# Split of the constant loads into two semaphores, an earlier theta preparation, a reordered last feed-forward tail, and filler matmuls between the dependent TensorE steps

A Trainium2 kernel in raw Bass, reviewed for correctness before it was run.

## The reference

~~~python
import numpy as np
import jax
import jax.numpy as jnp
def _softmax(x, axis=-1):
    return jax.nn.softmax(x, axis=axis)
def _gelu(x):
    return jax.nn.gelu(x, approximate=True)
def _silu(x):
    return jax.nn.silu(x)
def _sigmoid(x):
    return jax.nn.sigmoid(x)
def _layernorm(x, axis=-1, eps=1e-05):
    m = jnp.mean(x, axis=axis, keepdims=True)
    v = jnp.var(x, axis=axis, keepdims=True)
    return (x - m) / jnp.sqrt(v + eps)
def _scatter_add(tgt, idx, src, axis=0):
    return tgt.at[idx].add(src)
def _segment_sum(src, seg, n):
    return jax.ops.segment_sum(src, seg, n)
kernel_name = 'mk_seq_postln_d2_jaxref_r8_17c5dd'
def setup_inputs(seed: int=0):
    np.random.seed(seed)
    _w = jnp.asarray
    def _L0_attn_setup():
        import jax, jax.numpy as jnp
        import numpy as np
        D_MODEL = 128
        Q_HEADS = 16
        KV_HEADS = 4
        HEAD_DIM = D_MODEL // Q_HEADS
        KV_DIM = HEAD_DIM * KV_HEADS
        GROUPS = Q_HEADS // KV_HEADS
        LN_EPS = 1e-05
        NEG_INF = -10000000000.0
        key = jax.random.key(seed)
        ks = jax.random.split(key, 6)
        b, n = (2, 256)
        def xavier(k, fan_in, fan_out):
            limit = np.sqrt(6.0 / (fan_in + fan_out)).astype(np.float32)
            return jax.random.uniform(k, (fan_in, fan_out), jnp.float32, -limit, limit)
        return {'x': jax.random.normal(ks[0], (b, n, D_MODEL), jnp.float32), 'Wq': xavier(ks[1], D_MODEL, D_MODEL), 'bq': jnp.zeros((D_MODEL,), jnp.float32), 'Wk': xavier(ks[2], D_MODEL, KV_DIM), 'bk': jnp.zeros((KV_DIM,), jnp.float32), 'Wv': xavier(ks[3], D_MODEL, KV_DIM), 'bv': jnp.zeros((KV_DIM,), jnp.float32), 'ln_g': jnp.ones((D_MODEL,), jnp.float32), 'ln_b': jnp.zeros((D_MODEL,), jnp.float32), 'Wo': xavier(ks[4], D_MODEL, D_MODEL), 'bo': jnp.zeros((D_MODEL,), jnp.float32)}
    _L0_attn_in = _L0_attn_setup()
    def _L0_ffn_setup():
        import jax, jax.numpy as jnp
        import numpy as np
        B, S, D = (2, 256, 128)
        E, H, K = (8, 704, 2)
        N_RESERVED = 4
        key = jax.random.key(seed)
        ks = jax.random.split(key, 5)
        scale = 0.02
        x = jax.random.normal(ks[0], (B, S, D), dtype=jnp.float32)
        gate_w = jax.random.normal(ks[1], (E, D), dtype=jnp.float32) * scale
        w1 = jax.random.normal(ks[2], (E, D, H), dtype=jnp.float32) * scale
        w3 = jax.random.normal(ks[3], (E, D, H), dtype=jnp.float32) * scale
        w2 = jax.random.normal(ks[4], (E, H, D), dtype=jnp.float32) * scale
        return {'x': x, 'gate_w': gate_w, 'w1': w1, 'w2': w2, 'w3': w3}
    _L0_ffn_in = _L0_ffn_setup()
    def _L1_attn_setup():
        import jax, jax.numpy as jnp
        import numpy as np
        import math
        D_MODEL = 128
        D_QUERY = 64
        key = jax.random.key(seed)
        k1, k2, k3, k4 = jax.random.split(key, 4)
        X = jax.random.normal(k1, (4, 512, D_MODEL), dtype=jnp.float32)
        Wq = jax.random.normal(k2, (D_MODEL, D_QUERY), dtype=jnp.float32) * (1.0 / math.sqrt(D_MODEL))
        Wk = jax.random.normal(k3, (D_MODEL, D_QUERY), dtype=jnp.float32) * (1.0 / math.sqrt(D_MODEL))
        Wv = jax.random.normal(k4, (D_MODEL, D_MODEL), dtype=jnp.float32) * (1.0 / math.sqrt(D_MODEL))
        return {'X': X, 'Wq': Wq, 'Wk': Wk, 'Wv': Wv}
    _L1_attn_in = _L1_attn_setup()
    def _L1_ffn_setup():
        import jax, jax.numpy as jnp
        import numpy as np
        B, S, D_MODEL, D_FF = (4, 256, 128, 512)
        def _quantum_transform(hidden, theta, w_real, w_imag):
            imag = w_imag * jnp.sin(theta + hidden * 0.1)
            quantum_phase = jnp.cos(theta) * w_real + jnp.sin(theta) * w_imag
            return hidden + quantum_phase * imag * 0.1
        key = jax.random.key(seed)
        ks = jax.random.split(key, 8)
        return {'x': jax.random.normal(ks[0], (B, S, D_MODEL), dtype=jnp.float32), 'W1': jax.random.normal(ks[1], (D_MODEL, D_FF), dtype=jnp.float32) * (1.0 / np.sqrt(D_MODEL)), 'b1': jnp.zeros((D_FF,), dtype=jnp.float32), 'quantum_phases': jax.random.normal(ks[2], (D_FF,), dtype=jnp.float32) * (2.0 * np.pi), 'quantum_weights_real': jax.random.normal(ks[3], (D_FF,), dtype=jnp.float32) * 0.1, 'quantum_weights_imag': jax.random.normal(ks[4], (D_FF,), dtype=jnp.float32) * 0.1, 'W2': jax.random.normal(ks[5], (D_FF, D_MODEL), dtype=jnp.float32) * (1.0 / np.sqrt(D_FF)), 'b2': jnp.zeros((D_MODEL,), dtype=jnp.float32)}
    _L1_ffn_in = _L1_ffn_setup()
    _d = {'L0_attn_x': _L0_attn_in['x'], 'L0_attn_Wq': _L0_attn_in['Wq'], 'L0_attn_bq': _L0_attn_in['bq'], 'L0_attn_Wk': _L0_attn_in['Wk'], 'L0_attn_bk': _L0_attn_in['bk'], 'L0_attn_Wv': _L0_attn_in['Wv'], 'L0_attn_bv': _L0_attn_in['bv'], 'L0_attn_ln_g': _L0_attn_in['ln_g'], 'L0_attn_ln_b': _L0_attn_in['ln_b'], 'L0_attn_Wo': _L0_attn_in['Wo'], 'L0_attn_bo': _L0_attn_in['bo'], 'L0_ffn_gate_w': _L0_ffn_in['gate_w'], 'L0_ffn_w1': _L0_ffn_in['w1'], 'L0_ffn_w2': _L0_ffn_in['w2'], 'L0_ffn_w3': _L0_ffn_in['w3'], 'L1_attn_Wq': _L1_attn_in['Wq'], 'L1_attn_Wk': _L1_attn_in['Wk'], 'L1_attn_Wv': _L1_attn_in['Wv'], 'L1_ffn_W1': _L1_ffn_in['W1'], 'L1_ffn_b1': _L1_ffn_in['b1'], 'L1_ffn_quantum_phases': _L1_ffn_in['quantum_phases'], 'L1_ffn_quantum_weights_real': _L1_ffn_in['quantum_weights_real'], 'L1_ffn_quantum_weights_imag': _L1_ffn_in['quantum_weights_imag'], 'L1_ffn_W2': _L1_ffn_in['W2'], 'L1_ffn_b2': _L1_ffn_in['b2']}
    _x0 = _d['L0_attn_x']
    _d['L0_attn_x'] = jax.random.normal(jax.random.fold_in(jax.random.key(seed), 1), (4, 512, 128), dtype=_x0.dtype)
    del _x0
    return _d
def reference(L0_attn_x, L0_attn_Wq, L0_attn_bq, L0_attn_Wk, L0_attn_bk, L0_attn_Wv, L0_attn_bv, L0_attn_ln_g, L0_attn_ln_b, L0_attn_Wo, L0_attn_bo, L0_ffn_gate_w, L0_ffn_w1, L0_ffn_w2, L0_ffn_w3, L1_attn_Wq, L1_attn_Wk, L1_attn_Wv, L1_ffn_W1, L1_ffn_b1, L1_ffn_quantum_phases, L1_ffn_quantum_weights_real, L1_ffn_quantum_weights_imag, L1_ffn_W2, L1_ffn_b2):
    def _L0_attn_ref(x, Wq, bq, Wk, bk, Wv, bv, ln_g, ln_b, Wo, bo):
        import jax, jax.numpy as jnp
        import numpy as np
        D_MODEL = 128
        Q_HEADS = 16
        KV_HEADS = 4
        HEAD_DIM = D_MODEL // Q_HEADS
        KV_DIM = HEAD_DIM * KV_HEADS
        GROUPS = Q_HEADS // KV_HEADS
        LN_EPS = 1e-05
        NEG_INF = -10000000000.0
        b, n, _ = x.shape
        q = x @ Wq + bq
        k = x @ Wk + bk
        v = x @ Wv + bv
        q = q.reshape(b, n, GROUPS, KV_HEADS, HEAD_DIM)
        q = jnp.transpose(q, (0, 2, 3, 1, 4))
        k = k.reshape(b, n, KV_HEADS, HEAD_DIM)
        v = v.reshape(b, n, KV_HEADS, HEAD_DIM)
        scale = jnp.asarray(HEAD_DIM ** 0.5, q.dtype)
        q = q / scale
        attn_logits = jnp.einsum('bghnd,bmhd->bghnm', q, k)
        causal = jnp.tril(jnp.ones((n, n), dtype=bool))
        attn_logits = jnp.where(causal[None, None, None, :, :], attn_logits, NEG_INF)
        attn = jax.nn.softmax(attn_logits, axis=-1)
        out = jnp.einsum('bghnm,bmhd->bghnd', attn, v)
        out = jnp.transpose(out, (0, 3, 1, 2, 4)).reshape(b, n, D_MODEL)
        mu = jnp.mean(out, axis=-1, keepdims=True)
        var = jnp.var(out, axis=-1, keepdims=True)
        out = (out - mu) * jax.lax.rsqrt(var + LN_EPS) * ln_g + ln_b
        out = out @ Wo + bo
        return out
    def _L0_ffn_ref(x, gate_w, w1, w2, w3):
        import jax, jax.numpy as jnp
        import numpy as np
        B, S, D = (2, 256, 128)
        E, H, K = (8, 704, 2)
        N_RESERVED = 4
        b, s, d = x.shape
        T = b * s
        xf = x.reshape(T, d)
        logits = xf @ gate_w.T
        expert_ids = jnp.arange(E)
        logits = jnp.where(expert_ids[None, :] >= E - N_RESERVED, -jnp.inf, logits)
        weights = jax.nn.softmax(logits, axis=-1)
        top_w, top_idx = jax.lax.top_k(weights, K)
        top_w = top_w / jnp.sum(top_w, axis=-1, keepdims=True)
        cw = jnp.zeros((T, E), dtype=x.dtype).at[jnp.arange(T)[:, None], top_idx].add(top_w)
        h = jax.nn.silu(jnp.einsum('td,edh->teh', xf, w1)) * jnp.einsum('td,edh->teh', xf, w3)
        y = jnp.einsum('teh,ehd->ted', h, w2)
        out = jnp.einsum('te,ted->td', cw, y)
        return out.reshape(b, s, d)
    def _L1_attn_ref(X, Wq, Wk, Wv):
        import jax, jax.numpy as jnp
        import numpy as np
        import math
        D_MODEL = 128
        D_QUERY = 64
        B, T, _ = X.shape
        Q = X @ Wq
        K = X @ Wk
        V = X @ Wv
        scores = jnp.einsum('btd,bsd->bts', Q, K)
        causal = jnp.tril(jnp.ones((T, T), dtype=bool))
        scores = jnp.where(causal[None, :, :], scores, -jnp.inf)
        attn = jax.nn.softmax(scores / math.sqrt(D_QUERY), axis=2)
        return attn @ V
    def _L1_ffn_ref(x, W1, b1, quantum_phases, quantum_weights_real, quantum_weights_imag, W2, b2):
        import jax, jax.numpy as jnp
        import numpy as np
        B, S, D_MODEL, D_FF = (4, 256, 128, 512)
        def _quantum_transform(hidden, theta, w_real, w_imag):
            imag = w_imag * jnp.sin(theta + hidden * 0.1)
            quantum_phase = jnp.cos(theta) * w_real + jnp.sin(theta) * w_imag
            return hidden + quantum_phase * imag * 0.1
        hidden = jnp.einsum('bsd,df->bsf', x, W1) + b1
        q = _quantum_transform(hidden, quantum_phases, quantum_weights_real, quantum_weights_imag)
        act = jax.nn.relu(q)
        return jnp.einsum('bsf,fd->bsd', act, W2) + b2
    x = L0_attn_x
    x = _layernorm(x + _L0_attn_ref(x, L0_attn_Wq, L0_attn_bq, L0_attn_Wk, L0_attn_bk, L0_attn_Wv, L0_attn_bv, L0_attn_ln_g, L0_attn_ln_b, L0_attn_Wo, L0_attn_bo), axis=-1)
    x = _layernorm(x + _L0_ffn_ref(x, L0_ffn_gate_w, L0_ffn_w1, L0_ffn_w2, L0_ffn_w3), axis=-1)
    x = _layernorm(x + _L1_attn_ref(x, L1_attn_Wq, L1_attn_Wk, L1_attn_Wv), axis=-1)
    x = _layernorm(x + _L1_ffn_ref(x, L1_ffn_W1, L1_ffn_b1, L1_ffn_quantum_phases, L1_ffn_quantum_weights_real, L1_ffn_quantum_weights_imag, L1_ffn_W2, L1_ffn_b2), axis=-1)
    return x
_drawn_inputs = setup_inputs
def setup_inputs(seed=0):
    import zlib
    import numpy as np
    out = dict(_drawn_inputs(seed))
    spreads = {'L0_attn_bq': (0.0, 0.1),
     'L0_attn_bk': (0.0, 2.0),
     'L0_attn_bv': (0.0, 0.1),
     'L0_attn_ln_g': (1.0, 0.2),
     'L0_attn_ln_b': (0.0, 0.1),
     'L0_attn_bo': (0.0, 0.1),
     'L1_ffn_b1': (0.0, 0.1),
     'L1_ffn_b2': (0.0, 0.1)}
    factors = {'L0_ffn_gate_w': 8.0,
     'L0_ffn_w1': 6.137,
     'L0_ffn_w2': 6.175,
     'L0_ffn_w3': 6.101,
     'L1_ffn_quantum_phases': 8.0,
     'L1_ffn_quantum_weights_real': 34.26,
     'L1_ffn_quantum_weights_imag': 8.0}
    for name, (base, spread) in spreads.items():
        noise = np.random.default_rng([zlib.crc32(name.encode()), seed]).standard_normal(out[name].shape)
        drawn = base * np.exp(spread * noise) if base else spread * noise
        out[name] = jnp.asarray(drawn.astype(out[name].dtype))
    for name, factor in factors.items():
        out[name] = (out[name] * factor).astype(out[name].dtype)
    return out
~~~

## The kernel before

This version passed the check below.

Parts that the change does not touch are left out, as marked.

~~~python
from contextlib import ExitStack
import numpy as np
import concourse.bass as bass
from concourse import mybir
FP32 = mybir.dt.float32
FP32R = mybir.dt.float32r
BF16 = mybir.dt.bfloat16
I32 = mybir.dt.int32
ALU = mybir.AluOpType
ACT = mybir.ActivationFunctionType
AX = mybir.AxisListType
P = 128
B, S, D = 4, 512, 128
NT = S // P
H, G, HD = 4, 4, 8
NH = H * G
KV = H * HD
PARTS = 3
TERMS = PARTS * PARTS
ROWS = 96
E, FF0 = 4, 704
FULL = FF0 // P
TAIL = FF0 - FULL * P
NM = E * FF0 // P
DQ = 64
FF1 = 512
NF = FF1 // P
EPS = 1e-5
NEG = -1e30
SCALE0 = float(HD) ** -0.5
SCALE1 = float(DQ) ** -0.5
TWO_PI = 2.0 * np.pi
PI_C1 = 6.28125
PI_C2 = float(np.float32(TWO_PI - PI_C1))
TURN = float(np.nextafter(np.float32(TWO_PI), np.float32(0)))
ROUND = 1.5 * 2.0 ** 23
RSQRT_SEED = float(0x5F3759DF)
MAX_GROUPS = [(qt, h0, hn) for qt, hn in ((0, 4), (1, 2), (2, 1), (3, 1)) for h0 in range(0, NH, hn)]
UNITS = [[(0, h, 0, 0), (3, h, 512, 384), (1, h, 640, 128)] for h in range(H)]
UNITS.append([(2, h, 256 * h, 256) for h in range(H)])
NU = len(UNITS)
PLACE = {(kb, h): (u, col, q0) for u, unit in enumerate(UNITS) for kb, h, col, q0 in unit}
DOWN_BANKS = (5, 6, 7, 4)
W3_BANKS = [(1, 3)[m % 2] if m < 4 else (3, 6, 1)[m % 3] for m in range(NM)]
W3_BEFORE = [max([k for k in range(m) if W3_BANKS[k] == W3_BANKS[m]], default=None) for m in range(NM)]
GROUPS1 = [(0, 2), (2, 1), (3, 1)]
NB1 = len(GROUPS1)
EXPERT_TILES = [[FULL * e + j for j in range(FULL)] + [E * FULL + e // 2] for e in range(E)]
W_TURNS = 10
N_FRONT = 39
N_BACK = 57
X1, S1, T1, V1, A1 = (6, 8, 10), (11, 12, 17), (14, 15, 19), (15, 16, 19), (12, 13, 18)
DOWN_EARLY = 12
LN_STAGES = 14
X3_EARLY = 5
OUT_AT = 14
DOWN_AT = [(n + 1) * 44 // DOWN_EARLY - 2 for n in range(DOWN_EARLY)]
N_VEC = 4 * NF + E + 4
def tiles_of(dst, src):
    pairs = [(dst[:, 0:E * FULL, :].rearrange("p (e n) c -> p e (n c)", e=E), src[:, :, 0:FULL * P])]
    for m in range(E // 2):
        pairs.append((dst[:, E * FULL + m, :].rearrange("p (e c) -> p e c", e=2),
                      src[:, 2 * m:2 * m + 2, FULL * P:FF0]))
    return pairs
class Chain:
# ... lines 66 to 77 left out
    def end(self):
        assert self.n == self.per, (self.n, self.per)
def build(nc, x, Wq0, bq0, Wk0, bk0, Wv0, bv0, ln_g, ln_b, Wo0, bo0, gate_w, w1, w2, w3,
          Wq1, Wk1, Wv1, fW1, fb1, theta, w_real, w_imag, fW2, fb2, out):
    ctx = ExitStack()
    with ctx:
        def sb(name, shape, dt=FP32):
            return ctx.enter_context(nc.sbuf_tensor(name, shape, dt))
        def sem(name):
            return ctx.enter_context(nc.semaphore(name))
# ... lines 88 to 161 left out
        den1 = sb("den1", [P, 2, NT])
        x3 = sb("x3", [P, NT, D])
        actT = uT
        y = sb("y", [P, NT, D])
        xT = y[:].rearrange("p t d -> p (t d)")
        carry = sb("carry", [P, 1 + G * NU])
        stats = [sb(f"stats{n}", [P, NT, 6]) for n in range(2)]
        mv = [sb(f"mv{n}", [P, NT, 2]) for n in range(2)]
        ln_s = [sb(f"ln_s{n}", [P, 4, NT]) for n in range(2)]
        ps = ctx.enter_context(nc.psum_tensor("ps", [P, 8, 512], FP32))
        q_scr = nc.dram_tensor("q_scr", (PARTS, HD, NH, S), BF16, kind="Internal").ap()
        k_scr = nc.dram_tensor("k_scr", (PARTS, HD, H, S), BF16, kind="Internal").ap()
        w_in = sem("w_in")
        w_up_in = sem("w_up_in")
        w_down_in = sem("w_down_in")
        w_pool = sem("w_pool")
        w_zero = sem("w_zero")
        w_dve = sem("w_dve")
        w_act = sem("w_act")
        w_hi = sem("w_hi")
        w_lo = sem("w_lo")
        w_pe = sem("w_pe")
        x_in = sem("x_in")
        x_res = sem("x_res")
        qk_out = sem("qk_out")
# ... lines 187 to 244 left out
        dve_x3lo = sem("dve_x3lo")
        dve_ang = sem("dve_ang")
        dve_act = sem("dve_act")
        dve_y = sem("dve_y")
        ch1 = sem("ch1")
        NG = len(MAX_GROUPS)
        NQ = G * NU
        block = ctx.enter_context(nc.Block())
        x_v = x.rearrange("b (t p) d -> b p t d", p=P)
        out_v = out.rearrange("b (t p) d -> b p t d", p=P)
        def row(ap, n):
            return ap.rearrange("(a n) -> a n", a=1).to_broadcast([P, n])
        N_SMALL = 23
        Z_DOWN, Z_CONST = 2, 8
        def first(b):
            return isinstance(b, int) and b == 0
        @block.sync
        def _(sp):
            loads = []
            def load(dst, src):
                loads.append(sp.dma_start(dst, src).then_inc(w_in, 16))
            def load_x(b):
                if not first(b):
                    sp.wait_ge(x_res, 1 * b)
                sp.dma_start(xin[:], x_v[bass.ds(b, 1)].rearrange("a p t d -> p (a t) d")).then_inc(x_in, 16)
            def restack(b):
                for n, (scr, parts) in enumerate(((q_scr, qparts), (k_scr, kparts))):
                    sp.wait_ge(dve_qk, 2 * b + 1 + n)
                    for a in range(PARTS):
                        sp.dma_start(scr[a].rearrange("d h n -> h d n"), parts[:, a, :]).then_inc(qk_out, 16)
                sp.wait_ge(qk_out, 16 * 2 * PARTS * (b + 1))
                for a in range(PARTS):
                    rows = slice(PARTS * HD * a, PARTS * HD * (a + 1))
                    sp.dma_start(qstack[rows], q_scr[a].rearrange("d h n -> d (h n)").unsqueeze(0)
                                 .to_broadcast([PARTS, HD, NH * S])).then_inc(qk_in, 16)
                sp.dma_start(kstack[0:TERMS * HD], k_scr.rearrange("c d h n -> (c d) (h n)").unsqueeze(0)
                             .to_broadcast([PARTS, PARTS * HD, H * S])).then_inc(qk_in, 16)
            def restack_max(b):
                sp.wait_ge(dve_mrow, 2 * b + 2)
                for a in range(PARTS):
                    sp.dma_start(qstack[ROWS + a:ROWS + a + 1], mparts[:, a, :]).then_inc(m_in, 16)
            def store(b):
                sp.wait_ge(dve_y, 1 * b + 1)
                sp.dma_start(out_v[bass.ds(b, 1)].rearrange("a p t d -> p (a t) d"), y[:]).then_inc(y_out, 16)
            load_x(0)
            sp.wait_ge(w_pool, 1)
            for n, v in enumerate((theta, w_real, w_imag, fb1)):
                load(vec_rows[NF * n:NF * (n + 1), :], v.rearrange("(f p) -> f p", p=P))
            load(vec_rows[4 * NF:4 * NF + E, :], gate_w[0:E, :])
            for n, v in enumerate((bq0, ln_g, ln_b, bk0)):
                k = 4 * NF + E + n
                load(vec_rows[k:k + 1, 0:v.shape[0]], v.rearrange("(a n) -> a n", a=1))
            load(wq0[:], Wq0)
            load(wk0[:], Wk0)
            load(wv0[:], Wv0)
            load(bv_r[:], row(bv0, KV))
            load(bo_r[:], row(bo0, D))
            load(wo0[:], Wo0)
            load(f1[:], fW1)
            load(b2_r[:], row(fb2, D))
            load(wv1[:], Wv1)
            for half in range(2):
                load(wq1[:, half, :], Wq1)
                load(wk1[:, half, :], Wk1)
            load(f2[:], fW2.rearrange("(f p) d -> p f d", p=P))
            assert len(loads) == N_SMALL, len(loads)
            sp.dma_start(stage[:, 0], w1[0:E].rearrange("e d n -> d e n")).then_inc(w_up_in, 16)
            sp.dma_start(stage[:, 1], w3[0:E].rearrange("e d n -> d e n")).then_inc(w_up_in, 16)
            sp.wait_ge(w_zero, 2)
            restack(0)
            sp.wait_ge(w_pool, Z_DOWN)
            for e in range(E):
                n0 = e * (FULL + 1)
                sp.dma_start(down[:, n0:n0 + FULL, :],
                             w2[e, 0:FULL * P, :].rearrange("(j p) d -> p j d", p=P)).then_inc(w_down_in, 16)
                p0 = TAIL * (e % 2)
                sp.dma_start(down[p0:p0 + TAIL, n0 + FULL, :], w2[e, FULL * P:, :]).then_inc(w_down_in, 16)
            def element(b, more):
                if more:
                    load_x(b + 1)
                restack_max(b)
                if more:
                    restack(b + 1)
            element(0, True)
            with sp.Fori(1, B - 1) as b:
                element(b, True)
                store(b - 1)
            element(B - 1, False)
            store(B - 2)
            store(B - 1)
            sp.wait_ge(y_out, 16 * B + 1)
        @block.gpsimd
        def _(pool):
            gp = nc.gpsimd
            gp.memset(vec_rows[:], 0.0).then_inc(w_pool, 1)
            gp.memset(down[:, FULL::FULL + 1, :], 0.0).then_inc(w_pool, 1)
            pool.wait_ge(w_pool, 1)
# ... lines 342 to 354 left out
            pool.wait_ge(w_pool, 4)
            gp.tensor_copy(ident_h[:], ident[:]).then_inc(w_pool, 1)
            gp.memset(warm[:, 2:3], 0.0).then_inc(y_out, 1)
            def residual_x(b):
# ... lines 359 to 380 left out
            def residual_x3(b):
                pool.wait_ge(pe_x3, 1 * b + 1)
                gp.tensor_tensor(x3[:], x3[:], b2_r[:].unsqueeze(1).to_broadcast([P, NT, D]),
                                 ALU.add).then_inc(pool_x3, 1)
            pool.wait_ge(w_in, 16 * N_SMALL)
            residual_x(0)
            for n, (hi, lo) in enumerate(zip(up_hi, up_lo)):
# ... lines 388 to 403 left out
        def _(act):
            sc = nc.scalar
            def xT_out(b):
                act.wait_ge(pe_proj, 4 * b + 1)
                if not (isinstance(b, int) and b < 3):
                    act.wait_ge(y_out, 16 * (b - 2) + 1)
                sc.activation(xT, ps[:, 0, :], ACT.Copy).then_inc(act_xT, 1)
            def load_table(func, n):
                sc.activation(warm[:, n:n + 1], ident[:, 0:1], func)
            def part(b, which, a):
                dst, src, bias = ((qparts, ps[:, 1, :], bq_c), (kparts, ps[0:KV, 2, :], bk_c[0:KV]))[which]
                if a == 0:
                    act.wait_ge(pe_proj, 4 * b + 2 + which)
                    if which == 0 and not first(b):
                        act.wait_ge(qk_out, 16 * 2 * PARTS * b)
                    sc.activation(dst[:, a, :], src, ACT.Identity, bias=bias).then_inc(act_part, 1)
                else:
                    act.wait_ge(dve_part, 3 * b + 1 + which)
                    sc.activation(dst[:, a, :], rest[which], ACT.Copy).then_inc(act_part, 1)
            def exps(b, n):
                g, u = n // NU, n % NU
                act.wait_ge(pe_unit, NQ * b + n + 1)
                if n == 0 and first(b):
                    act.wait_ge(w_lo, 7)
                if g < 2:
                    if u == 0 and not first(b):
                        act.wait_ge(pe_down, NT * b)
                else:
                    act.wait_ge(pe_av, G * b + g - 1)
                pair = 2 * (n % 2)
                sc.activation(probs[:, g % 2, u, :].rearrange("p (a n) -> p a n", a=2),
                              ps[:, pair:pair + 2, :], ACT.Exp, scale=SCALE0).then_inc(act_exp, 1)
            def zT_out(b):
                act.wait_ge(pe_tail, 4 * b + 1)
                sc.activation(zT[:], ps[:, 7, :], ACT.Identity, bias=lnb_c,
                              scale=lng_c).then_inc(act_zT, 1)
            def x1T_out(b):
                act.wait_ge(pe_tail, 4 * b + 3)
                if not first(b):
                    act.wait_ge(pe_up, 2 * NM * b)
                sc.activation(x1_hi[:], ps[:, 7, :], ACT.Copy).then_inc(act_x1T, 1)
                act.wait_ge(dve_x1lo, 1 * b + 1)
                sc.activation(x1T[:], ps[:, 7, :], ACT.Copy).then_inc(act_x1T, 1)
            def gate_tanh(b):
                act.wait_ge(dve_lg, 2 * b + 2)
                sc.activation(lgx[:, 3], lgx[:, 2], ACT.Tanh).then_inc(act_gate, 1)
            def silus(b, m):
                act.wait_ge(pe_up, 2 * NM * b + 2 * m + 1)
                if not (first(b) and m < 3):
                    act.wait_ge(dve_hid, NM * b + m - 2)
                sc.activation(silu[:, m % 3, :], ps[:, 2 * (m % 2), :], ACT.Silu).then_inc(act_silu, 1)
            def qk1_out(b):
                act.wait_ge(pe_x2, 4 * b + 2)
                sc.activation(q1[:], ps[:, 6, :], ACT.Copy).then_inc(act_qk1, 1)
                act.wait_ge(pe_x2, 4 * b + 3)
                sc.activation(k1a[:], ps[:, 5, :], ACT.Copy).then_inc(act_qk1, 1)
            def exp1(b, n):
                t0, nt = GROUPS1[n]
                act.wait_ge(dve_m1, NB1 * b + n + 1)
                if n == 2:
                    act.wait_ge(pe_pT, NB1 * b + 1)
                col = 0
                for t in range(t0, t0 + nt):
                    w = (t + 1) * P
                    last = sc.activation(prob1[n][:, col:col + w], ps[:, 5 + n % 2, col:col + w], ACT.Exp,
                                         bias=nmax1[:, 1, t:t + 1], scale=SCALE1,
                                         accum_out=den1[:, 0, t:t + 1])
                    col += w
                last.then_inc(act_p1, 1)
            def x3_out(b):
                act.wait_ge(pe_x3, 1 * b + 1)
                sc.activation(x3_hi[:], ps[:, 6, :], ACT.Copy).then_inc(act_x3, 1)
            def hidden1_out(b, f):
                act.wait_ge(pe_h1, NF * b + f + 1)
                sc.activation(actT[:, f, :], ps[:, 5 + f % 2, :], ACT.Identity, bias=fb1_c[:, f:f + 1])
                sc.activation(ang[:, f, :], ps[:, 5 + f % 2, :], ACT.Identity, bias=th[:, 0, f:f + 1],
                              scale=0.1 / TWO_PI).then_inc(act_h1, 1)
            def sines(b, f):
                act.wait_ge(dve_ang, NF * b + f + 1)
                sc.activation(ang[:, f, :], ang[:, f, :], ACT.Sin, scale=TURN).then_inc(act_sin, 1)
            def rectify(b, f):
                act.wait_ge(dve_act, NF * b + f + 1)
                sc.activation(actT[:, f, :], actT[:, f, :], ACT.Relu).then_inc(act_relu, 1)
            xT_out(0)
            act.wait_ge(w_dve, 1)
            for a in range(2):
                for which in range(2):
                    part(0, which, a)
            act.wait_ge(w_up_in, 32)
            for n, hi in enumerate(up_hi):
                for dst, src in tiles_of(hi, stage[:, n]):
                    sc.activation(dst, src, ACT.Copy).then_inc(w_hi, 1)
            sc.activation(f1_hi[:], f1[:], ACT.Copy).then_inc(w_hi, 1)
            act.wait_ge(w_dve, W_TURNS)
            sc.activation(th[:, 4:6, :], th[:, 2:4, :], ACT.Sin, scale=TURN).then_inc(w_act, 1)
            def element(b, more, back):
                prev = b - 1
                for n in range(NQ):
                    exps(b, n)
                    if back and n == X1[1]:
                        qk1_out(prev)
                    for k in range(NB1):
                        if back and A1[k] == n:
                            exp1(prev, k)
                if more:
                    xT_out(b + 1)
                    part(b + 1, 0, 0)
                    part(b + 1, 1, 0)
                zT_out(b)
                load_table(ACT.Silu, 0)
                if back:
                    x3_out(prev)
# ... lines 516 to 518 left out
                if back:
                    hidden1_out(prev, 0)
                x1T_out(b)
                if back:
                    hidden1_out(prev, 1)
                for m in range(NM):
                    if more and m in (1, 2):
                        act.wait_ge(dve_qk, 2 * b + 2 + m)
                    silus(b, m)
                    if back and m in (0, 1):
                        hidden1_out(prev, m + 2)
                    if back and m == 3:
                        for f in range(NF):
                            sines(prev, f)
                    if back and 6 <= m < 10:
                        rectify(prev, m - 6)
                    if m == 6:
                        gate_tanh(b)
                load_table(ACT.Exp, 1)
            element(0, True, False)
            with act.Fori(1, B - 1) as b:
                element(b, True, True)
            element(B - 1, False, True)
            last = B - 1
            qk1_out(last)
            for n in range(NB1):
                exp1(last, n)
            x3_out(last)
            hidden1_out(last, 0)
            hidden1_out(last, 1)
            for f in range(NF):
                sines(last, f)
                rectify(last, f)
                if f + 2 < NF:
                    hidden1_out(last, f + 2)
        @block.tensor
        def _(pe):
            mm, tr = nc.tensor.matmul, nc.tensor.transpose
            def split3(dst, hi, lo, vhi, vlo):
                mm(dst, hi, vhi, start=True, stop=False)
                mm(dst, hi, vlo, start=False, stop=False)
                return mm(dst, lo, vhi, start=False, stop=True)
            def cols(t):
                return slice(t * P, (t + 1) * P)
            def project(b):
                pe.wait_ge(x_in, 16 * b + 16)
                for t in range(NT):
                    last = tr(ps[:, 0, cols(t)], xin[:, t, :], ident[:])
                last.then_inc(pe_proj, 1)
            def project_qk(b):
                pe.wait_ge(act_xT, 1 * b + 1)
                mm(ps[:, 1, :], wq0[:], xT, start=True, stop=True).then_inc(pe_proj, 1)
                mm(ps[0:KV, 2, :], wk0[:], xT, start=True, stop=True).then_inc(pe_proj, 1)
            def project_v(b):
                for t in range(NT):
                    last = mm(ps[:, 3, KV * t:KV * (t + 1)], xT[:, cols(t)], wv0[:], start=True, stop=True)
                last.then_inc(pe_proj, 1)
            def scores_for_max(b, j):
                qt, h0, hn = MAX_GROUPS[j]
                n, bank = (qt + 1) * P, j % 4
                if j == 0:
                    pe.wait_ge(qk_in, 16 * (PARTS + 1) * (b + 1))
                if j >= 4:
                    pe.wait_ge(dve_max, NG * b + j - 3)
                elif j in (0, 2) and not first(b):
                    pe.wait_ge(dve_hid, NM * b - 1 + j // 2)
                for k in range(hn):
                    dst = ps[:, bank, k * n:(k + 1) * n]
                    mm(dst, qstack[0:ROWS, h0 + k, cols(qt)], kstack[0:ROWS, (h0 + k) % H, 0:n],
                       start=True, stop=False)
                    last = mm(dst[:, qt * P:n], ident_h[:], future_h[:, 0, :], start=False, stop=True)
                last.then_inc(pe_max, 1)
            def transpose_max(b):
                pe.wait_ge(dve_max, NG * (b + 1))
                for t in range(NT):
                    last = tr(ps[0:NH, 0, cols(t)], negmax[:, t, :], ident[:])
                last.then_inc(pe_mrow, 1)
            def exact_unit(b, n):
                g, u = n // NU, n % NU
                pair = 2 * (n % 2)
                if n == 0:
                    pe.wait_ge(m_in, 16 * PARTS * (b + 1))
                if n >= 2:
                    pe.wait_ge(act_exp, NQ * b + n - 1)
# ... lines 603 to 676 left out
            def project1(b, k):
# ... lines 678 to 682 left out
                elif k == 1:
                    pe.wait_ge(dve_x2T, 1 * b + 1)
                    mm(ps[:, 6, :], wq1[:].rearrange("p a d -> p (a d)"), x2T[:], start=True, stop=True).then_inc(pe_x2, 1)
                    mm(ps[:, 5, :], wk1[:].rearrange("p a d -> p (a d)"), x2T[:], start=True, stop=True).then_inc(pe_x2, 1)
                else:
                    pe.wait_ge(dve_q1, 1 * b + 1)
# ... lines 689 to 714 left out
            def values1(b, n):
# ... lines 716 to 718 left out
                for t in range(t0, t0 + nt):
                    for kb in range(t + 1):
                        last = mm(ps[:, 5 + n % 2, cols(t - t0)], probT1[n][:, cols(k)], v1[:, kb, :],
                                  start=(kb == 0), stop=(kb == t))
                        k += 1
                last.then_inc(pe_av1, 1)
            def transpose_x3(b):
                pe.wait_ge(dve_x3, 1 * b + 1)
                for t in range(NT):
                    last = tr(ps[:, 6, cols(t)], x3[:, t, :], ident[:])
                last.then_inc(pe_x3, 1)
            def hidden1(b, f):
                if f == 0:
                    pe.wait_ge(dve_x3lo, 1 * b + 1)
                if f >= 2:
                    pe.wait_ge(act_h1, NF * b + f - 1)
                split3(ps[:, 5 + f % 2, :], f1_hi[:, cols(f)], f1_lo[:, cols(f)],
                       x3_hi[:], x3_lo[:]).then_inc(pe_h1, 1)
            def output1(b, f):
                if f == 0:
                    pe.wait_ge(act_h1, NF * b + 3)
                pe.wait_ge(act_relu, NF * b + f + 1)
                for t in range(NT):
                    last = mm(ps[:, 5, cols(t)], actT[:, f, cols(t)], f2[:, f, :], start=(f == 0 and t == 0),
                              stop=(f == NF - 1), skip_group_check=True)
                if f == NF - 1:
                    last.then_inc(pe_y, 1)
            pe.wait_ge(w_pool, Z_CONST)
            pe.wait_ge(w_in, 16 * N_SMALL)
            tr(ps[:, 5, 0:N_VEC], vec_rows[:], ident[0:N_VEC, 0:N_VEC]).then_inc(w_pe, 1)
            project(0)
            project_qk(0)
            project_v(0)
            def element(b, more, back):
                prev = b - 1
                chunk = 0
                for j in range(NG):
                    scores_for_max(b, j)
                    if back and j in DOWN_AT:
                        experts_down(prev, chunk // E, chunk % E)
                        chunk += 1
                transpose_max(b)
                while back and chunk < NT * E:
                    experts_down(prev, chunk // E, chunk % E)
                    chunk += 1
                for n in range(NQ):
                    exact_unit(b, n)
                    for step, at in ((project1, X1), (scores1, S1), (transpose_p1, T1), (values1, V1)):
                        for k in range(len(at)):
                            if back and at[k] == n:
                                step(prev, k)
                    if n > NU and 1 <= n % NU <= 3:
                        values(b, n // NU - 1, n % NU - 1)
                for k in range(3):
                    values(b, G - 1, k)
                for t in range(NT):
                    transpose_o(b, t)
                if more:
                    project(b + 1)
                    project_qk(b + 1)
                transpose_z(b)
                project_out(b)
                if back:
                    transpose_x3(prev)
                if more:
                    project_v(b + 1)
                if back:
                    hidden1(prev, 0)
                    hidden1(prev, 1)
                transpose_x1(b)
                if first(b):
                    pe.wait_ge(w_lo, 7)
                for m in range(NM):
                    experts_up(b, m, more)
                    if m == 1:
                        gate(b)
                        if back:
                            hidden1(prev, 2)
                            hidden1(prev, 3)
                    if back and 9 <= m < 13:
                        output1(prev, m - 9)
                if first(b):
                    pe.wait_ge(w_down_in, 16 * 2 * E)
            element(0, True, False)
            with pe.Fori(1, B - 1) as b:
                element(b, True, True)
            element(B - 1, False, True)
            for chunk in range(NT * E):
                experts_down(B - 1, chunk // E, chunk % E)
# ... lines 808 to 819 left out
        def _(dve):
# ... lines 821 to 823 left out
            def per_tile(ap):
                return ap.unsqueeze(2).to_broadcast([P, NT, D])
            def layer_norm(chain, n, src, dst, done, stages=range(LN_STAGES)):
                s = ln_s[n]
                for k in stages:
# ... lines 829 to 854 left out
                    else:
                        for t in range(NT):
                            last = ve.tensor_scalar(dst[:, t, :], src[:, t, :], mv[n][:, t, 0:1],
                                                    s[:, 1, t:t + 1], ALU.subtract, ALU.mult)
                        last.then_inc(done, 1)
            def part_rest(b, which, a):
                dst, src, bias = ((qparts, ps[:, 1, :], bq_c), (kparts, ps[0:KV, 2, :], bk_c[0:KV]))[which]
# ... lines 862 to 866 left out
                else:
                    ve.tensor_tensor(dst[:, 2, :], work, dst[:, 1, :], ALU.subtract).then_inc(dve_qk, 1)
            def values_in(b):
                dve.wait_ge(pe_proj, 4 * b + 4)
# ... lines 871 to 876 left out
            def maxima(b, j):
# ... lines 878 to 882 left out
                ve.tensor_reduce(negmax[:, qt, h0:h0 + hn],
                                 ps[:, j % 4, 0:hn * n].rearrange("p (h n) -> p h n", h=hn),
                                 axis=AX.X, op=ALU.max, negate=True).then_inc(dve_max, 1)
            def max_parts(b):
                dve.wait_ge(pe_mrow, 1 * b + 1)
                if not first(b):
                    dve.wait_ge(m_in, 16 * PARTS * b)
                front.link(ve.tensor_copy(mparts[:, 0, :], ps[0:NH, 0, :]))
                ve.tensor_tensor(mrow[:], ps[0:NH, 0, :], mparts[:, 0, :], ALU.subtract).then_inc(dve_mrow, 1)
# ... lines 892 to 1030 left out
            def x3_lower(b):
                dve.wait_ge(act_x3, 1 * b + 1)
                ve.tensor_tensor(x3_lo[:], ps[:, 6, :], x3_hi[:].bitcast(FP32), ALU.subtract).then_inc(dve_x3lo, 1)
            def angle(b, f, k):
                a = ang[:, f, :]
                if k == 0:
                    dve.wait_ge(act_h1, NF * b + f + 1)
                    if f:
                        dve.wait_ge(dve_ang, NF * b + f)
                    back.mark(ve.tensor_scalar(ang_n[:], a, ROUND, ROUND, ALU.add, ALU.subtract))
                else:
                    back.wait()
                    ve.tensor_tensor(a, a, ang_n[:], ALU.subtract).then_inc(dve_ang, 1)
            def activate(b, f):
                dve.wait_ge(act_sin, NF * b + f + 1)
                ve.scalar_tensor_tensor(actT[:, f, :], ang[:, f, :], th[:, 1, f:f + 1],
                                        actT[:, f, :], ALU.mult, ALU.add).then_inc(dve_act, 1)
            def norm_out(b, k):
# ... lines 1049 to 1055 left out
                if k == LN_STAGES - 1:
                    back.end()
            def prepare():
                k = [1]
                def step(ins):
                    k[0] += 1
                    ins.then_inc(w_dve, 1)
                    dve.wait_ge(w_dve, k[0])
                step(ve.tensor_scalar(th[:, 6, :], theta_c, 1.0 / TWO_PI, None, ALU.mult))
                step(ve.tensor_scalar(th[:, 6, :], th[:, 6, :], ROUND, ROUND, ALU.add, ALU.subtract))
                step(ve.scalar_tensor_tensor(th[:, 7, :], th[:, 6, :], -PI_C1, theta_c, ALU.mult, ALU.add))
                step(ve.scalar_tensor_tensor(th[:, 7, :], th[:, 6, :], -PI_C2, th[:, 7, :], ALU.mult, ALU.add))
                step(ve.tensor_scalar(th[:, 7, :], th[:, 7, :], 1.0 / TWO_PI, 0.5, ALU.mult, ALU.min))
                step(ve.tensor_scalar(th[:, 2, :], th[:, 7, :], -0.5, None, ALU.max))
                step(ve.tensor_scalar(th[:, 7, :], th[:, 2, :], 0.25, None, ALU.add))
                step(ve.tensor_scalar(th[:, 6, :], th[:, 7, :], ROUND, ROUND, ALU.add, ALU.subtract))
                step(ve.tensor_tensor(th[:, 3, :], th[:, 7, :], th[:, 6, :], ALU.subtract))
                assert k[0] == W_TURNS
                dve.wait_ge(w_act, 1)
                step(ve.tensor_tensor(th[:, 6, :], th[:, 5, :], w_real_c, ALU.mult))
                step(ve.tensor_tensor(th[:, 7, :], th[:, 4, :], w_imag_c, ALU.mult))
                step(ve.tensor_tensor(th[:, 6, :], th[:, 6, :], th[:, 7, :], ALU.add))
                step(ve.scalar_tensor_tensor(th[:, 0, :], fb1_c, 0.1 / TWO_PI, th[:, 2, :], ALU.mult, ALU.add))
                step(ve.scalar_tensor_tensor(th[:, 1, :], th[:, 6, :], 0.1, w_imag_c, ALU.mult, ALU.mult))
            ve.memset(qstack[64:P].rearrange("p h n -> p (h n)").bitcast(FP32), 0.0)
            ve.memset(kstack[64:P].rearrange("p h n -> p (h n)").bitcast(FP32), 0.0).then_inc(w_zero, 1)
            dve.wait_ge(w_zero, 1)
            ve.memset(kstack[ROWS:ROWS + PARTS], 1.0).then_inc(w_zero, 1)
            dve.wait_ge(w_in, 16 * N_SMALL)
            dve.wait_ge(w_pe, 1)
            ve.tensor_copy(vecs[:], ps[:, 5, 0:N_VEC]).then_inc(w_dve, 1)
            dve.wait_ge(w_dve, 1)
            part_rest(0, 0, 1)
            part_rest(0, 1, 1)
            part_rest(0, 0, 2)
            values_in(0)
            part_rest(0, 1, 2)
            def element(b, more, has_back):
                prev = b - 1
                front.begin(b)
                for j in range(NG):
                    maxima(b, j)
                max_parts(b)
                if first(b):
                    prepare()
                if has_back:
                    mix(prev, (0, 1))
                    mix(prev, (2, 3))
                    norm_x2(prev)
                    x2T_out(prev)
                    qk_halves1(prev)
                uT_out(b, 0)
                if has_back:
                    v1_out(prev)
                    maximum1(prev, 0)
                    maximum1(prev, 1)
                    probs_out1(prev, 0)
# ... lines 1113 to 1149 left out
                for m in range(NM):
# ... lines 1151 to 1164 left out
                    if has_back and OUT_AT <= m < OUT_AT + LN_STAGES // 2:
                        norm_out(prev, 2 * (m - OUT_AT))
                        norm_out(prev, 2 * (m - OUT_AT) + 1)
            element(0, True, False)
            with dve.Fori(1, B - 1) as b:
                element(b, True, True)
            element(B - 1, False, True)
            last_b = B - 1
            mix(last_b, (0, 1))
            mix(last_b, (2, 3))
            norm_x2(last_b)
            x2T_out(last_b)
            qk_halves1(last_b)
            v1_out(last_b)
            for k in (0, 2):
                for step in (maximum1, probs_out1, attend1):
                    for n in range(k, min(k + 2, NB1)):
                        step(last_b, n)
            for k in range(LN_STAGES):
                norm_x3(last_b, k)
            x3_lower(last_b)
            for f in (0, 1):
                for k in range(2):
                    angle(last_b, f, k)
            for f in range(NF):
                activate(last_b, f)
                if f + 2 < NF:
                    for k in range(2):
                        angle(last_b, f + 2, k)
            for k in range(LN_STAGES):
                norm_out(last_b, k)
_INS = ['L0_attn_x', 'L0_attn_Wq', 'L0_attn_bq', 'L0_attn_Wk', 'L0_attn_bk', 'L0_attn_Wv', 'L0_attn_bv',
        'L0_attn_ln_g', 'L0_attn_ln_b', 'L0_attn_Wo', 'L0_attn_bo', 'L0_ffn_gate_w', 'L0_ffn_w1', 'L0_ffn_w2',
        'L0_ffn_w3', 'L1_attn_Wq', 'L1_attn_Wk', 'L1_attn_Wv', 'L1_ffn_W1', 'L1_ffn_b1',
        'L1_ffn_quantum_phases', 'L1_ffn_quantum_weights_real', 'L1_ffn_quantum_weights_imag', 'L1_ffn_W2',
        'L1_ffn_b2']
def kernel(**inputs):
    import concourse.bacc as _bacc
    from concourse.bass_utils import run_bass_kernel_spmd as _run
    nc = _bacc.Bacc("TRN2", target_bir_lowering=False, num_devices=1)
    arrays, args = {}, []
    for name in _INS:
        a = np.ascontiguousarray(inputs[name])
        arrays[f"in_{name}"] = a
        args.append(nc.dram_tensor(f"in_{name}", a.shape, mybir.dt.from_np(a.dtype), kind="ExternalInput").ap())
    args.append(nc.dram_tensor("out_0", (B, S, D), FP32, kind="ExternalOutput").ap())
# ... lines 1211 to 1214 left out
~~~

## The change

The start-up is shortened. The 13 loads that the first projection and `vecs` need signal `w_first`, the other 10 signal `w_in`, and the large `w1`/`w3` loads are issued between the two groups. `prepare()` moves into the prologue, and its `Sin`, already before the exponentials, moves ahead of ACT's `w_up_in` wait. In the last feed-forward, angles, sines and activations are software-pipelined over the four feature blocks. `keep_clock` issues throw-away identity matmuls into idle PSUM bank 0 wherever TensorE would wait in the serial tail, so that its clock stays at the high rate.

~~~diff
--- before.py
+++ after.py
@@ -49,8 +49,9 @@
 W_TURNS = 10
 N_FRONT = 39
 N_BACK = 57
 X1, S1, T1, V1, A1 = (6, 8, 10), (11, 12, 17), (14, 15, 19), (15, 16, 19), (12, 13, 18)
+FILL = (8, 3, 4, 6)
 DOWN_EARLY = 12
 LN_STAGES = 14
 X3_EARLY = 5
 OUT_AT = 14
@@ -170,8 +171,9 @@
         ln_s = [sb(f"ln_s{n}", [P, 4, NT]) for n in range(2)]
         ps = ctx.enter_context(nc.psum_tensor("ps", [P, 8, 512], FP32))
         q_scr = nc.dram_tensor("q_scr", (PARTS, HD, NH, S), BF16, kind="Internal").ap()
         k_scr = nc.dram_tensor("k_scr", (PARTS, HD, H, S), BF16, kind="Internal").ap()
+        w_first = sem("w_first")
         w_in = sem("w_in")
         w_up_in = sem("w_up_in")
         w_down_in = sem("w_down_in")
         w_pool = sem("w_pool")
@@ -253,17 +255,16 @@
         x_v = x.rearrange("b (t p) d -> b p t d", p=P)
         out_v = out.rearrange("b (t p) d -> b p t d", p=P)
         def row(ap, n):
             return ap.rearrange("(a n) -> a n", a=1).to_broadcast([P, n])
-        N_SMALL = 23
+        N_FIRST, N_SMALL = 13, 10
         Z_DOWN, Z_CONST = 2, 8
         def first(b):
             return isinstance(b, int) and b == 0
         @block.sync
         def _(sp):
-            loads = []
-            def load(dst, src):
-                loads.append(sp.dma_start(dst, src).then_inc(w_in, 16))
+            def load(dst, src, done=w_in):
+                sp.dma_start(dst, src).then_inc(done, 16)
             def load_x(b):
                 if not first(b):
                     sp.wait_ge(x_res, 1 * b)
                 sp.dma_start(xin[:], x_v[bass.ds(b, 1)].rearrange("a p t d -> p (a t) d")).then_inc(x_in, 16)
@@ -288,17 +289,19 @@
                 sp.dma_start(out_v[bass.ds(b, 1)].rearrange("a p t d -> p (a t) d"), y[:]).then_inc(y_out, 16)
             load_x(0)
             sp.wait_ge(w_pool, 1)
             for n, v in enumerate((theta, w_real, w_imag, fb1)):
-                load(vec_rows[NF * n:NF * (n + 1), :], v.rearrange("(f p) -> f p", p=P))
-            load(vec_rows[4 * NF:4 * NF + E, :], gate_w[0:E, :])
+                load(vec_rows[NF * n:NF * (n + 1), :], v.rearrange("(f p) -> f p", p=P), w_first)
+            load(vec_rows[4 * NF:4 * NF + E, :], gate_w[0:E, :], w_first)
             for n, v in enumerate((bq0, ln_g, ln_b, bk0)):
                 k = 4 * NF + E + n
-                load(vec_rows[k:k + 1, 0:v.shape[0]], v.rearrange("(a n) -> a n", a=1))
-            load(wq0[:], Wq0)
-            load(wk0[:], Wk0)
-            load(wv0[:], Wv0)
-            load(bv_r[:], row(bv0, KV))
+                load(vec_rows[k:k + 1, 0:v.shape[0]], v.rearrange("(a n) -> a n", a=1), w_first)
+            load(wq0[:], Wq0, w_first)
+            load(wk0[:], Wk0, w_first)
+            load(wv0[:], Wv0, w_first)
+            load(bv_r[:], row(bv0, KV), w_first)
+            for w, src in enumerate((w1, w3)):
+                sp.dma_start(stage[:, w], src[0:E].rearrange("e d n -> d e n")).then_inc(w_up_in, 16)
             load(bo_r[:], row(bo0, D))
             load(wo0[:], Wo0)
             load(f1[:], fW1)
             load(b2_r[:], row(fb2, D))
@@ -306,11 +309,8 @@
             for half in range(2):
                 load(wq1[:, half, :], Wq1)
                 load(wk1[:, half, :], Wk1)
             load(f2[:], fW2.rearrange("(f p) d -> p f d", p=P))
-            assert len(loads) == N_SMALL, len(loads)
-            sp.dma_start(stage[:, 0], w1[0:E].rearrange("e d n -> d e n")).then_inc(w_up_in, 16)
-            sp.dma_start(stage[:, 1], w3[0:E].rearrange("e d n -> d e n")).then_inc(w_up_in, 16)
             sp.wait_ge(w_zero, 2)
             restack(0)
             sp.wait_ge(w_pool, Z_DOWN)
             for e in range(E):
@@ -488,15 +488,17 @@
             act.wait_ge(w_dve, 1)
             for a in range(2):
                 for which in range(2):
                     part(0, which, a)
+            act.wait_ge(w_dve, W_TURNS)
+            sc.activation(th[:, 4:6, :], th[:, 2:4, :], ACT.Sin, scale=TURN).then_inc(w_act, 1)
             act.wait_ge(w_up_in, 32)
             for n, hi in enumerate(up_hi):
                 for dst, src in tiles_of(hi, stage[:, n]):
                     sc.activation(dst, src, ACT.Copy).then_inc(w_hi, 1)
+            act.wait_ge(w_in, 16 * N_SMALL)
             sc.activation(f1_hi[:], f1[:], ACT.Copy).then_inc(w_hi, 1)
-            act.wait_ge(w_dve, W_TURNS)
-            sc.activation(th[:, 4:6, :], th[:, 2:4, :], ACT.Sin, scale=TURN).then_inc(w_act, 1)
+            load_table(ACT.Exp, 1)
             def element(b, more, back):
                 prev = b - 1
                 for n in range(NQ):
                     exps(b, n)
@@ -543,15 +545,18 @@
             qk1_out(last)
             for n in range(NB1):
                 exp1(last, n)
             x3_out(last)
-            hidden1_out(last, 0)
-            hidden1_out(last, 1)
+            load_table(ACT.Sin, 0)
             for f in range(NF):
-                sines(last, f)
+                hidden1_out(last, f)
+                if f >= 2:
+                    sines(last, f - 2)
+            sines(last, 2)
+            rectify(last, 0)
+            sines(last, 3)
+            for f in range(1, NF):
                 rectify(last, f)
-                if f + 2 < NF:
-                    hidden1_out(last, f + 2)
         @block.tensor
         def _(pe):
             mm, tr = nc.tensor.matmul, nc.tensor.transpose
             def split3(dst, hi, lo, vhi, vlo):
@@ -572,8 +577,11 @@
             def project_v(b):
                 for t in range(NT):
                     last = mm(ps[:, 3, KV * t:KV * (t + 1)], xT[:, cols(t)], wv0[:], start=True, stop=True)
                 last.then_inc(pe_proj, 1)
+            def keep_clock(n, bank):
+                for _ in range(n):
+                    mm(ps[:, bank, 0:P], ident[:], ident[:], start=True, stop=True)
             def scores_for_max(b, j):
                 qt, h0, hn = MAX_GROUPS[j]
                 n, bank = (qt + 1) * P, j % 4
                 if j == 0:
@@ -743,13 +751,14 @@
                               stop=(f == NF - 1), skip_group_check=True)
                 if f == NF - 1:
                     last.then_inc(pe_y, 1)
             pe.wait_ge(w_pool, Z_CONST)
-            pe.wait_ge(w_in, 16 * N_SMALL)
+            pe.wait_ge(w_first, 16 * N_FIRST)
             tr(ps[:, 5, 0:N_VEC], vec_rows[:], ident[0:N_VEC, 0:N_VEC]).then_inc(w_pe, 1)
             project(0)
             project_qk(0)
             project_v(0)
+            pe.wait_ge(w_in, 16 * N_SMALL)
             def element(b, more, back):
                 prev = b - 1
                 chunk = 0
                 for j in range(NG):
@@ -775,18 +784,22 @@
                     transpose_o(b, t)
                 if more:
                     project(b + 1)
                     project_qk(b + 1)
+                keep_clock(FILL[0], 0)
                 transpose_z(b)
+                keep_clock(FILL[1], 0)
                 project_out(b)
                 if back:
                     transpose_x3(prev)
                 if more:
                     project_v(b + 1)
                 if back:
                     hidden1(prev, 0)
                     hidden1(prev, 1)
+                keep_clock(FILL[2], 0)
                 transpose_x1(b)
+                keep_clock(FILL[3], 0)
                 if first(b):
                     pe.wait_ge(w_lo, 7)
                 for m in range(NM):
                     experts_up(b, m, more)
@@ -1078,27 +1091,26 @@
                 step(ve.scalar_tensor_tensor(th[:, 0, :], fb1_c, 0.1 / TWO_PI, th[:, 2, :], ALU.mult, ALU.add))
                 step(ve.scalar_tensor_tensor(th[:, 1, :], th[:, 6, :], 0.1, w_imag_c, ALU.mult, ALU.mult))
             ve.memset(qstack[64:P].rearrange("p h n -> p (h n)").bitcast(FP32), 0.0)
             ve.memset(kstack[64:P].rearrange("p h n -> p (h n)").bitcast(FP32), 0.0).then_inc(w_zero, 1)
-            dve.wait_ge(w_zero, 1)
-            ve.memset(kstack[ROWS:ROWS + PARTS], 1.0).then_inc(w_zero, 1)
-            dve.wait_ge(w_in, 16 * N_SMALL)
+            dve.wait_ge(w_first, 16 * N_FIRST)
             dve.wait_ge(w_pe, 1)
             ve.tensor_copy(vecs[:], ps[:, 5, 0:N_VEC]).then_inc(w_dve, 1)
             dve.wait_ge(w_dve, 1)
             part_rest(0, 0, 1)
             part_rest(0, 1, 1)
             part_rest(0, 0, 2)
             values_in(0)
             part_rest(0, 1, 2)
+            dve.wait_ge(w_zero, 1)
+            ve.memset(kstack[ROWS:ROWS + PARTS], 1.0).then_inc(w_zero, 1)
+            prepare()
             def element(b, more, has_back):
                 prev = b - 1
                 front.begin(b)
                 for j in range(NG):
                     maxima(b, j)
                 max_parts(b)
-                if first(b):
-                    prepare()
                 if has_back:
                     mix(prev, (0, 1))
                     mix(prev, (2, 3))
                     norm_x2(prev)
@@ -1182,16 +1194,15 @@
                         step(last_b, n)
             for k in range(LN_STAGES):
                 norm_x3(last_b, k)
             x3_lower(last_b)
-            for f in (0, 1):
+            for f in range(NF):
                 for k in range(2):
                     angle(last_b, f, k)
-            for f in range(NF):
-                activate(last_b, f)
-                if f + 2 < NF:
-                    for k in range(2):
-                        angle(last_b, f + 2, k)
+                if f >= 2:
+                    activate(last_b, f - 2)
+            activate(last_b, 2)
+            activate(last_b, 3)
             for k in range(LN_STAGES):
                 norm_out(last_b, k)
 _INS = ['L0_attn_x', 'L0_attn_Wq', 'L0_attn_bq', 'L0_attn_Wk', 'L0_attn_bk', 'L0_attn_Wv', 'L0_attn_bv',
         'L0_attn_ln_g', 'L0_attn_ln_b', 'L0_attn_Wo', 'L0_attn_bo', 'L0_ffn_gate_w', 'L0_ffn_w1', 'L0_ffn_w2',
~~~

## The check

The check is the build for the chip, then a run in the instruction-level simulator with its race detector on. The run must end, and the outputs must be finite and agree with the reference within bounds. The ways it can end:

A. it passes
B. a data race: two accesses to the same memory (SBUF, PSUM or DRAM) that nothing orders, a PSUM bank conflict among them
C. a semaphore race: a wait that different increments can meet, or an increment or clear that is not ordered with a wait and can change what the wait sees
D. deadlock or hang: instructions wait on each other for ever, whether the build finds the cycle, the simulator stops, or the run times out
E. NaN or inf turns up in an output or on the way
F. wrong values: finite, but they differ from the reference by more than the check allows
G. a read of memory that was never written or still holds another tile's data, or an access out of bounds
H. the build refuses the kernel: no space, an operand or instruction that the hardware rules do not allow, or a check of the builder such as low-precision accumulation
I. the chip stops the program with an error

## The review, before the run

**Filler matmuls (highest risk).** `keep_clock` writes `ps[:, 0, 0:P]` 8+3+4+6 = 21 times per element with no wait of its own, so bank 0 must have no outstanding reader over the whole stretch.
- With `more`, `project(b + 1)` fills bank 0 and ACT's `xT_out(b + 1)` reads it. `project_qk` waits `act_xT >= b+2` before the first filler, so that read is over.
- In the last element there is no `project`. The last bank-0 tenant is unit 18 (pair 0), read by `exps(b, 18)`. `values(b, G - 1, k)` consumes that unit's probabilities and must wait for its exponential. `project(b + 1)` already relied on this, since it waits only for `x_in`.
- `transpose_o` cannot target bank 0, because the old `project` would have overwritten its output unguarded.
- `transpose_z` and `transpose_x1` use bank 7, `transpose_x3` bank 6, `hidden1` banks 5 and 6, and `project_v` bank 3.
- `project_out` is not shown. If its output were in bank 0, `keep_clock(FILL[2], 0)` would overwrite it while VectorE reads. Banks 4 and 7 are free and more natural there.
- The next real writer of bank 0 is `experts_up(b, 0)`, on the same in-order engine.
- The Trainium skill's PSUM page says a starting matmul clears the written-bits of its whole bank; no accumulation group is open in bank 0 then.
- `ident` is complete after `Z_CONST` and already serves as an fp32 operand.

**Load counts.** `w_first`: 4 + 1 + 4 + 4 = 13, waited as 208 by PE and DVE. `w_in`: 5 + 4 + 1 = 10, waited as 160 by PE, ACT and Pool. Every wait is for the full total, so partial completions cannot satisfy it.

**Consumers of each group.**
- DVE dropped its `w_in` wait; its prologue needs `vec_rows` (through PE) and `bv_r`, both in the first group.
- ACT reads `f1` after its new `w_in` wait.
- Pool kept its wait before `residual_x(0)`.
- PE waits `w_in` before `element(0, ...)`, ahead of any use of `wo0`, `wq1`, `wk1`, `wv1` and `f2`.
- The `stage` loads had no wait beyond `w_pool` before, and still have none.

**Prologue cycle.** DVE runs `part_rest` and `values_in`, which need ACT's four `part` calls and PE's `project_v(0)`. It then sets the `kstack` ones row (`w_zero` = 2) and runs nine steps, taking `w_dve` from 1 to 10 = `W_TURNS`. ACT finishes its parts before waiting for 10, then raises `w_act`. SP waits for `w_zero` 2 only after issuing all small and up loads, and no `part_rest` on trip 0 needs `restack(0)`. There is no cycle. `w_hi` order is unchanged at six pieces, then `f1_hi`.

**Last tail.** ACT runs h0 h1 h2 s0 h3 s1 s2 r0 s3 r1 r2 r3. DVE runs a0 a1 a2 act0 a3 act1 act2 act3.
- s0 needs a0; act0 needs s0; s1 needs a1; a3 needs h3; act1 needs s1.
- s2 needs a2; r0 needs act0; s3 needs a3. All of these come earlier in the other engine.
- Each semaphore still rises in order of f. `ang_n` stays guarded by `dve.wait_ge(dve_ang, NF * b + f)`. The four `back.mark` calls remain, so `back.end()` counts the same.
- PE's tail is not shown. `hidden1(f)` for f >= 2 needs only h(f-2), and `output1(0)` needs three `act_h1` and r0. With all `hidden1` before `output1`, as in the loop body, this works. If `output1(0)` came before `hidden1(3)`, h3 and r0 would deadlock.

**Smaller points.** `load_table` writes `warm` columns 0 and 1 while Pool writes column 2. Its read of `ident` is ordered through `pe_proj`. `Sin` of an identity column is in range. The arithmetic is unchanged, so numerics are the same.

Least trust: bank 0 during `keep_clock(FILL[2], 0)`, then the unseen PE tail.

A 0.84, B 0.06, C 0.01, D 0.04, E 0.01, F 0.02, G 0.01, H 0.01, I 0.00

Forecast: A.

## The result

The version passed the check.

## Which parts matter

Each of these was run through the same check:

- the change without its part at lines 263 to 312 (from `loads = []`) of the kernel before: was refused by the build ("AssertionError: 23 /   line 1224, in kernel: build(nc, *args) /   line 263, in build: @block.sync")
- the change without its part at lines 492 to 553 (from `act.wait_ge(w_up_in, 32)`) of the kernel before: failed with a data race ("RaceCondition: Single-core race (core 0) / READ(f1) without proper synchronization with prior op WRITE(f1) that updates w_in to 48, but this READ only waited on w_in >= 0. The prior op is SDMA packets on HWDGE queue of SP (qSPDynamicHW) engines 0,1,2,3,4,5,6,7,8,9,10,11,12,13,14,15 (#18 on engine 0). / Prior Instruction I-71 :  SP DMACopy out=[dt.float32@f1_set:[[512, 128], [1, 512]]] in=[dt.float32@in_L1_ffn_W1_set:[[512, 128], [1, 512]]] queue=qSPDynamicHW mode=Copy oob_is_err=True cce_op=AluOpType.bypass single_packet=False ant_dge_precooked=True  upd")

## Why

The pass rests on four places, and the two reduced versions bear on the first of them.

**The split of the loads.** `w_first` counts 4 vector loads, `gate_w`, the 4 rows `bq0`, `ln_g`, `ln_b` and `bk0`, three weights and `bv_r`: 13, waited for as 16 * 13 = 208. `w_in` counts `bo_r`, `wo0`, `f1`, `b2_r`, `wv1`, four halves and `f2`: 10, waited for as 160. Each wait shown asks for the whole total, so no mix of partial completions can meet it.

Two runs decide how tightly the edits are tied.
- With the old loading code left in, the build stopped on `assert len(loads) == N_SMALL, len(loads)`: it counts 23, and `N_SMALL` is now 10.
- With the old ACT code left in, the detector reported READ(f1) against the load "that updates w_in to 48", with the read having "only waited on w_in >= 0". The value 48 is the third load on `w_in`, which is `f1`.

Before the change, ACT reached `f1_hi` after `w_dve`, which DVE raised only after the full `w_in`. It was also covered by the `pe_proj` wait in `xT_out(0)`, because PE began its projections after the full `w_in`. Both engines now wait only for `w_first` at those points, so both indirect covers are gone. The new `act.wait_ge(w_in, 16 * N_SMALL)` before `f1_hi` restores the order. On PE the same job is done by `pe.wait_ge(w_in, 16 * N_SMALL)` before `element`; leaving that one out is not run.

**`keep_clock` in bank 0.** The helper has no wait, so its position protects it.
- When there is a next batch, it follows `project_qk(b + 1)`, which waits `act_xT` >= b + 2. ACT has then copied bank 0 into `xT`. Moving the first call between `project` and `project_qk` could overwrite the transposes before `xT_out` has read them (not run).
- In the last element, the last exact unit in bank 0 is unit 18. Its exponential must be over before `values(b, G - 1, k)` can use its probabilities. The wait inside `values` is left out above.
- Later PE writes to the bank come after the fillers in the same instruction stream.

**`prepare()` in the prologue.** `vecs` takes `w_dve` to 1, and nine steps take it to 10 = `W_TURNS`. ACT has issued its four `part` calls by then, runs `Sin` and raises `w_act`. DVE raises `w_zero` to 2 before `prepare()`, so SP's `restack(0)` does not wait for the sine either. ACT and DVE do not wait for each other in a ring.

**The last feed-forward.** ACT runs h0 h1 h2 s0 h3 s1 s2 r0 s3 r1 r2 r3. DVE runs a0 a1 a2 act0 a3 act1 act2 act3. On DVE, a2 comes before act0 and needs h2; on ACT, h2 comes before r0, and r0 needs act0. That agrees.

The new DVE order needs the new ACT order. In the old ACT order, r0 stands before h2. In the new DVE order, a2 stands before act0. ACT would wait at r0 for act0, while DVE waited at a2 for h2. This deadlock is not run: the version with the old ACT code also had the old tail, but the race on `f1` is the failure reported.

**What is not settled.** No run isolates the fillers, the move of `prepare()` or the new tail. The bank of `project_out`, the waits in `values` and the PE tail are left out above. The pass shows that they fit, not by which line.

## On a chip

The pass says nothing about whether the 21 filler matmuls per element keep the array at its high clock. The Trainium skill's page on TensorE and the clock gate says the gate follows activity in a free-running window of about 3.4 µs, so the gain has to be measured on a chip. That the fillers collide with no ScalarE or VectorE access to bank 0 rests on the code's waits and on the clean race-detector run.

## The review in hindsight

The forecast was right. The deciding step was to trace bank 0 by its tenants: `project_qk` waits for `act_xT` before the first filler, and the last element has no `project`, so unit 18 was examined separately. The second decisive step was the consumer list for each load group. It named "ACT reads `f1` after its new `w_in` wait", and the run without the ACT part failed on exactly that read.

The interleaving of the last feed-forward was written out correctly, including the condition under which `output1(0)` would deadlock with `hidden1(3)`.

The review stopped short in one place. It noted that DVE dropped its `w_in` wait and checked DVE's own reads, but did not say that the full `w_in` waits of DVE and PE had also covered ACT's read of `f1`, through `w_dve` and `pe_proj`. Those links show why the new ACT wait is necessary. It also did not remark that the new DVE tail order would deadlock with the old ACT tail order. Neither gap affects the forecast.

## What to carry to other kernels

When one load semaphore is split in two, list every reader of every loaded buffer on every engine, including readers that were covered only through another engine's wait. Here the old ACT code had no wait of its own for `f1`, and it raced in the version where DVE and PE no longer waited for the whole group before the steps that ACT waits on. Recount the loads on each semaphore and wait for the full total, since the Trainium skill's page on DMA says intermediate values do not tell which bytes have landed.
